# A change to a kernel

A Trainium2 kernel in raw Bass. Each change is traced through the code before it is run; then its result is given, and at the end why.

## The inputs

The reference program's inputs, by name, type and shape:

~~~text
x: float32 [128, 64, 128]
ctx_1024: float32 [128, 64, 128]
mask_BxSxS2_ik1: int32 [128, 64, 64]
L0_attn_Wqkv_w: float32 [384, 128]
L0_attn_Wqkv_b: float32 [384]
L0_attn_out_w: float32 [128, 128]
L0_attn_out_b: float32 [128]
L0_attn_distance_decay: float32 [1]
L0_xattn_Wq: float32 [128, 128]
L0_xattn_bq: float32 [128]
L0_xattn_Wk: float32 [32, 128]
L0_xattn_bk: float32 [32]
L0_xattn_Wv: float32 [32, 128]
L0_xattn_bv: float32 [32]
L0_xattn_Wo: float32 [128, 128]
L0_xattn_bo: float32 [128]
L0_xattn_ln_g: float32 [128]
L0_xattn_ln_b: float32 [128]
L0_ffn_router_w: float32 [8, 128]
L0_ffn_router_b: float32 [8]
L0_ffn_W: float32 [8, 128, 256]
L0_ffn_V: float32 [8, 128, 256]
L0_ffn_W_out: float32 [8, 256, 128]
L1_attn_Wq: float32 [128, 1024]
L1_attn_Wk: float32 [128, 1024]
L1_attn_Wv: float32 [128, 1024]
L1_attn_Wo: float32 [1024, 128]
L1_attn_bo: float32 [128]
L1_xattn_w_cq: float32 [128]
L1_xattn_b_cq: float32 []
L1_xattn_w_c: float32 [128]
L1_xattn_b_c: float32 []
L1_xattn_w_q: float32 [128]
L1_xattn_b_q: float32 []
L1_xattn_W_l: float32 [128, 512]
L1_xattn_b_l: float32 [128]
L1_ffn_wr: float32 [128, 8]
L1_ffn_br: float32 [8]
L1_ffn_w1: float32 [8, 128, 512]
L1_ffn_b1: float32 [8, 512]
L1_ffn_w2: float32 [8, 512, 128]
L1_ffn_b2: float32 [8, 128]
~~~

## The kernel

This version passes the check below. Parts that the changes do not touch are left out, as marked.

~~~python
from contextlib import ExitStack, contextmanager
import numpy as np
import concourse.bass as bass
from concourse import mybir
F32 = mybir.dt.float32
BF16 = mybir.dt.bfloat16
I32 = mybir.dt.int32
U32 = mybir.dt.uint32
ALU = mybir.AluOpType
ACT = mybir.ActivationFunctionType
AX = mybir.AxisListType
P = 128
# ... lines 13 to 51 left out
def late(t, n):
    return not isinstance(t, int) or t >= n
def has(t, tiles):
    return not isinstance(t, int) or 0 <= t < tiles
# ... lines 56 to 68 left out
class LoadedStats:
# ... lines 70 to 72 left out
    def sums(self, n):
# ... lines 74 to 80 left out
    def aggregate(self, n):
# ... lines 82 to 97 left out
    def step(self, n):
        if n < self.count:
            self.sums(n)
        if n:
            self.aggregate(n - 1)
# ... lines 103 to 186 left out
def small_head_attentions(nc, k):
    NT = k.tiles
# ... lines 189 to 192 left out
    with ExitStack() as c:
        def sb(n, shape, dt=F32):
            return c.enter_context(nc.sbuf_tensor(f"sa_{n}", shape, dt))
        def ps(n, shape):
            return c.enter_context(nc.psum_tensor(f"sa_{n}", shape, F32))
# ... lines 198 to 203 left out
        q_sb = sb("q", [P, 2, P])
# ... lines 205 to 225 left out
        ps_q = ps("ps_q", [P, 512])
# ... lines 227 to 235 left out
        gain_ps, shift_ps, score_ps = ps_q[:, P:2 * P], ps_q[:, 2 * P:3 * P], ps_q[:, 3 * P:3 * P + NE]
# ... lines 237 to 244 left out
        q_made, q_ready = sem("q_made"), sem("q_ready")
        kv_made, k_ready, v_ready, km_ready = sem("kv_made"), sem("k_ready"), sem("v_ready"), sem("km_ready")
        s_made, s_taken, mx_ready = sem("s_made"), sem("s_taken"), sem("mx_ready")
# ... lines 248 to 252 left out
        xb_ready, x_added, o_kept = sem("xb_ready"), sem("x_added"), sem("o_kept")
        summed, mv_ready = sem("summed"), sem("mv_ready")
        FOLDS = NT + 8
# ... lines 256 to 271 left out
        def is_cross(n, cross):
            return n >= NT if isinstance(n, int) else cross
# ... lines 274 to 276 left out
        def _(sp):
            def load_mask(g):
                if g >= 2:
                    sp.wait_ge(masks_made, g - 1)
                sp.dma_start(mask_in[:, g % 2], k.in_mask[g * GROUP:(g + 1) * GROUP].rearrange("n p s -> p n s"))\
                  .then_inc(mask_loaded[g % 2], 16)
            load_mask(0)
            load_mask(1)
            issue_loads(sp, k.later_loads, later_loaded)
            for g in range(2, NT // GROUP):
                load_mask(g)
            sp.wait_ge(zeroed, 1)
            for n in range(2 * NT // ZEROED):
                rows = k.choice_dram[n * ZEROED:(n + 1) * ZEROED].rearrange("n p c -> (n p) c")
                sp.dma_start(rows.rearrange("(q r) c -> q r c", q=P), zero_rows[:]).then_inc(zeros_stored, 16)
            for t in range(NT):
                if t >= 4:
                    sp.wait_ge(kv_made, NT + t - 3)
                sp.dma_start(ctx_t[:, t % 4, :], k.in_ctx_t[t]).then_inc(ctx_loaded[t % 4], 16)
            sp.wait_ge(later_loaded, 16 * len(k.later_loads))
            sp.wait_ge(zeros_stored, 16 * (2 * NT // ZEROED))
        @block.gpsimd
        def _(pool):
            pool.memset(v_quad[:], 0.0).then_inc(setup, 1)
            pool.memset(vbd[:], 0.0).then_inc(setup, 1)
            pool.memset(head_ones[:], 0.0).then_inc(setup, 1)
            pool.memset(mean_rows[:], 1.0 / P).then_inc(folds_begun, 1)
            pool.memset(zero_rows[:], 0.0).then_inc(zeroed, 1)
            pool.wait_ge(zeroed, 1)
            pool.wait_ge(setup, 3)
            for n in range(2):
                pool.memset(head_ones[0:SEQ, n, 2 * n], 1.0)
                pool.memset(head_ones[SEQ:P, n, 2 * n + 1], 1.0)
            pool.memset(vbd[0:SEQ, :, :, :, 0, D0:D0 + 1], 1.0)
            pool.memset(vbd[SEQ:P, :, :, :, 1, D0:D0 + 1], 1.0).then_inc(setup, 1)
            def subtract_max(n, t, v, cross):
                pool.wait_ge(mx_ready, n + 1)
                pool.tensor_tensor(sd[:, v % 4], sd[:, v % 4], mx[:, v % 4].unsqueeze(2).to_broadcast([P, H0, SEQ]),
                                   ALU.subtract).then_inc(sub_ready, 1)
            def split_heads(n, t, v, cross):
                pool.wait_ge(k_ready, n + 1)
                if late(n, 2):
                    pool.wait_ge(s_made, n - 1)
                pool.tensor_tensor(km[:, v % 2], bc(k_sb[:, v % 2], 1, GRP), k.head_mask[:].to_broadcast([P, GRP, P]),
                                   ALU.mult).then_inc(km_ready, 1)
            def add_bias(n, t, v, cross):
                if cross:
                    pool.wait_ge(o_ready, n + 1)
                    pool.tensor_tensor(k.o_all[:, t], o_sb[:, v % 2].rearrange("p h d -> p (h d)"), k.x_bv_rows[:],
                                       ALU.add).then_inc(o_kept, 1)
                else:
                    if late(n, 2):
                        pool.wait_ge(x_added, n - 1)
                    pool.tensor_tensor(xb[:, v % 2], k.x_res[:, t], k.a_bo[:], ALU.add).then_inc(xb_ready, 1)
            def scales(i):
                if 12 <= i < 16:
                    for part in ((0,), (1,), (2,), (3, 4))[i - 12]:
                        loaded_half(None).scales(pool, part)
                for begin, ready, tiles, mean_var, ln_scale, ln_shift, newton in (
                        (NT - 7, EARLY, slice(0, EARLY), k.mean_var, k.ln_scale, k.ln_shift, early_newton),
                        (NT + 9, NT, slice(EARLY, NT), k.mean_var, k.ln_scale, k.ln_shift, late_newton),
                        (ITEMS - 7, NT + EARLY, slice(0, EARLY), k.o_mean_var, k.o_scale, k.o_shift, o_newton)):
                    if begin <= i < begin + PARTS:
                        if i == begin:
                            pool.wait_ge(mv_ready, ready)
                        layer_norm_scales_part(pool, k, mean_var[:, tiles], ln_scale[:, tiles], ln_shift[:, tiles], newton,
                                               i - begin)
            def step(i, u, cross):
                for stage, behind in ((split_heads, 3), (add_bias, 8), (subtract_max, 4)):
                    n = i - behind
                    if has(n, ITEMS):
                        over = is_cross(n, cross)
                        stage(n, n - NT if over else n, (u - behind) % SLOTS, over)
                if isinstance(i, int):
                    scales(i)
            items(pool, step, 8)
        @block.tensor
        def _(pe):
            pe.wait_ge(setup, 4)
            def x_transpose(n, t, v, cross):
                pe.wait_ge(xn_ready, n + 1)
                if late(n, 1):
                    pe.wait_ge(xt_ready, n)
                pe.transpose(xt_ps, xn[:, v % 2], k.ident[:]).then_inc(xt_made, 1)
            def fold_means():
                pe.wait_ge(later_loaded, 16 * len(k.later_loads))
                pe.wait_ge(folds_begun, 1)
                pe.wait_ge(gained, 2)
                pe.matmul(gain_ps, mean_rows[:], gain[:], start=True, stop=True)
                pe.matmul(shift_ps, shift_rows[:], k.x_wo[:], start=True, stop=True)
                pe.matmul(score_ps, mean_rows[:], k.f0_rw[:], start=True, stop=True).then_inc(means_made, 1)
            def project(n, t, v, cross):
                wq, wk, wv = (k.x_wq, k.x_wk, k.x_wv) if cross else (k.a_wq, k.a_wk, k.a_wv)
                pe.wait_ge(xt_ready, n + 1)
                if late(n, 1):
                    pe.wait_ge(q_ready, n)
                if isinstance(n, int) and n == FOLDS:
                    fold_means()
                if isinstance(n, int) and n == FOLDS + 1:
                    pe.wait_ge(centred, 3)
                pe.matmul(ps_q[:, 0:P], wq[:], xt[:, v % 2], start=True, stop=True).then_inc(q_made, 1)
                if late(n, 1):
                    pe.wait_ge(v_ready, n)
                if cross:
                    pe.wait_ge(ctx_loaded[v % 4], 16 + 4 * (t - v % 4))
                kv = ctx_t[:, v % 4] if cross else xt[:, v % 2]
                pe.matmul(ps_kv[:, 0], wk[:], kv, start=True, stop=True)
                for b in range(2):
                    for half in range(2):
                        mm = pe.matmul(ps_kv[half * SEQ:(half + 1) * SEQ, 1 + b], kv[:, b * SEQ:(b + 1) * SEQ],
                                       wv[:, half], start=True, stop=True)
                mm.then_inc(kv_made, 1)
            def scores(n, t, v, cross):
                pe.wait_ge(q_ready, n + 1)
                pe.wait_ge(km_ready, n + 1)
                if late(n, 3):
                    pe.wait_ge(pt_ready, n - 2)
                if late(n, 1):
                    pe.wait_ge(s_taken, n)
                for g in range(H0 // GRP):
                    of = slice(g * GRP * D0, (g + 1) * GRP * D0)
                    for b in range(2):
                        rows = slice(b * SEQ, (b + 1) * SEQ)
                        mm = pe.matmul(s_ps[rows, g], q_sb[of, v % 2, rows], km[of, v % 2, :, rows],
                                       start=True, stop=True)
                mm.then_inc(s_made, 1)
            def p_transpose(n, t, v, cross):
                pe.wait_ge(p_ready, n + 1)
                if has(n + 2, ITEMS):
                    pe.wait_ge(half_taken, n + 3)
                else:
                    pe.wait_ge(pt_ready, n)
                flat = sd[:, v % 4].rearrange("p (n h) s -> p n (h s)", h=2)
                for m in range(PAIRS):
                    mm = pe.transpose(pt_ps[:, m], flat[:, m], k.ident[:])
                mm.then_inc(pt_made, 1)
            def values(n, t, v, cross):
                pe.wait_ge(pt_ready, n + 1)
                pe.wait_ge(v_ready, n + 1)
                if late(n, 1):
                    pe.wait_ge(o_ready, n)
                if not cross:
                    for heads in (v_quad, head_ones):
                        for b in range(2):
                            rows = slice(b * SEQ, (b + 1) * SEQ)
                            for odd in range(2):
                                for n2 in range(PAIRS // 2):
                                    of = slice(n2 * 4 * D0, (n2 + 1) * 4 * D0)
                                    if heads is v_quad:
                                        to, w = o_by_dim, v_quad[:, v, b * PAIRS // 2 + n2, 2 * odd:2 * odd + 2]\
                                            .rearrange("p q d -> p (q d)")
                                    else:
                                        to, w = total_by_dim, head_ones[:, odd].rearrange("p q d -> p (q d)")
                                    mm = pe.matmul(to[of, rows], w, pt[:, v % 2, 2 * n2 + odd, rows],
                                                   start=(odd == 0), stop=(odd == 1))
                    mm.then_inc(o_made, 1)
                    return
                for m in range(PAIRS):
                    for b in range(2):
                        rows = slice(b * SEQ, (b + 1) * SEQ)
                        mm = pe.matmul(o_ps[rows, 2 * m:2 * m + 2], pt[:, v % 2, m, rows], vbd[:, v, b, m],
                                       start=True, stop=True)
                mm.then_inc(o_made, 1)
            def out_project(n, t, v, cross):
                if cross:
                    return
                pe.wait_ge(ot_ready, n + 1)
                pe.wait_ge(xt_ready, n + 8)
                pe.matmul(y_ps, ot_sb[:, v % 2], k.a_wo[:], start=True, stop=True).then_inc(y_made, 1)
            def step(i, u, cross):
                for stage, behind in ((scores, 4), (project, 2), (x_transpose, 1), (p_transpose, 6),
                                      (out_project, 8), (values, 7)):
                    n = i - behind
                    if has(n, ITEMS):
                        over = is_cross(n, cross)
                        stage(n, n - NT if over else n, (u - behind) % SLOTS, over)
            items(pe, step, 8)
        @block.scalar
        def _(act):
            act.wait_ge(setup, 4)
            def normalise(n, t, v, cross):
                if late(n, 2):
                    act.wait_ge(xt_made, n - 1)
                act.activation(xn[:, v % 2], k.x_res[:, t], ACT.Identity, scale=k.ln_scale[:, bass.ds(t, 1)],
                               bias=k.ln_shift[:, bass.ds(t, 1)]).then_inc(xn_ready, 1)
            def x_copy(n, t, v, cross):
                act.wait_ge(xt_made, n + 1)
# ... lines 464 to 469 stand in the diff
                    act.wait_ge(km_ready, n - 1)
                act.activation(k_sb[:, v % 2], ps_kv[:, 0], ACT.Identity, bias=(k.x_bk if cross else k.a_bk)[:])\
                   .then_inc(k_ready, 1)
                if late(n, SLOTS):
                    act.wait_ge(o_made, n - SLOTS + 1)
                if cross:
                    act.copy(vbd[:, v, :, :, :, 0:D0], ps_kv[:, 1:3].rearrange("p b (n h d) -> p b n h d", h=2, d=D0))\
                       .then_inc(v_ready, 1)
                else:
                    act.copy(v_quad[:, v, :, 0:4:3], ps_kv[:, 1:3].rearrange("p b (n q x) -> p (b n) q x", q=2, x=2 * D0))\
                       .then_inc(v_ready, 1)
            def exponential(n, t, v, cross):
                act.wait_ge(sub_ready, n + 1)
                act.activation(sd[:, v % 4], sd[:, v % 4], ACT.Exp, scale=scale).then_inc(p_ready, 1)
            def p_copy(n, t, v, cross):
                act.wait_ge(pt_made, n + 1)
                if late(n, 2):
                    act.wait_ge(o_made, n - 1)
                act.copy(pt[:, v % 2], pt_ps).then_inc(pt_ready, 1)
            def o_copy(n, t, v, cross):
                if cross:
                    return
                act.wait_ge(o_ready, n + 1)
                if late(n, 2):
                    act.wait_ge(y_made, n - 1)
# ... lines 495 to 501 stand in the diff
                        over = is_cross(n, cross)
                        stage(n, n - NT if over else n, (u - behind) % SLOTS, over)
                if isinstance(i, int) and i == 2 * SLOTS - 1:
                    act.wait_ge(rest_newton, SCALED)
                if isinstance(i, int) and i == NT - 1:
                    act.wait_ge(early_newton, SCALED)
                if isinstance(i, int) and i == NT + 2 * SLOTS - 1:
                    act.wait_ge(late_newton, SCALED)
            items(act, step, 6)
        @block.vector
        def _(dve):
            def softmax(n, t, v, cross):
                dve.wait_ge(s_made, n + 1)
                if late(n, 4):
                    dve.wait_ge(pt_made, n - 3)
                if cross:
                    for g in range(H0 // GRP):
                        masked = dve.scalar_tensor_tensor(out=sd[:, v % 4, GRP * g:GRP * (g + 1)],
                                                          in0=bc(k.mask_all[:, t], 1, GRP), scalar=NEG,
                                                          in1=s_ps[:, g].rearrange("p (h s) -> p h s", s=SEQ),
                                                          op0=ALU.mult, op1=ALU.add)
                        if g == 1:
                            masked.then_inc(half_taken, 1)
                    masked.then_inc(s_taken, 1)
                else:
                    by_group = sd[:, v % 4].rearrange("p (g h) s -> p g (h s)", h=GRP)
                    decays = bc(decay_all[:].rearrange("p h s -> p (h s)"), 1, 2)
                    dve.tensor_tensor(by_group[:, 0:2], s_ps[:, 0:2], decays, ALU.mult).then_inc(half_taken, 1)
# ... lines 530 to 543 stand in the diff
                dve.tensor_tensor(k.x_bo_all[:], k.x_bo[:], shift_ps, ALU.add).then_inc(centred, 1)
                dve.tensor_tensor(k.f0_rw_centred[:], k.f0_rw[:], score_ps, ALU.subtract).then_inc(centred, 1)
            def divide(n, t, v, cross):
                dve.wait_ge(o_made, n + 1)
                if not cross:
                    dve.reciprocal(rec_by_dim[:], total_by_dim).then_inc(rec_ready, 1)
                    if late(n, 2):
                        dve.wait_ge(ot_ready, n - 1)
                    dve.wait_ge(rec_ready, n + 1)
                    dve.tensor_tensor(o_sb[:, v % 2].rearrange("p h d -> p (h d)"), o_by_dim, rec_by_dim[:], ALU.mult)\
                       .then_inc(o_ready, 1)
                    return
                dve.reciprocal(rec[:, v % 2], o_ps[:, :, D0]).then_inc(rec_ready, 1)
                if late(n, 2):
                    if is_cross(n - 2, cross):
                        dve.wait_ge(o_kept, t - 1)
                    else:
                        dve.wait_ge(ot_ready, n - 1)
                dve.wait_ge(rec_ready, n + 1)
                dve.tensor_tensor(o_sb[:, v % 2], o_ps[:, :, 0:D0], rec[:, v % 2].unsqueeze(2).to_broadcast([P, H0, D0]),
                                  ALU.mult).then_inc(o_ready, 1)
            def residual(n, t, v, cross):
                if not cross:
                    dve.wait_ge(xb_ready, n + 1)
                    dve.wait_ge(y_made, n + 1)
                    dve.tensor_tensor(k.x_res[:, t], y_ps, xb[:, v % 2], ALU.add).then_inc(x_added, 1)
            def sums(n, t, v, cross):
                if cross:
                    dve.wait_ge(o_kept, t + 1)
                else:
                    dve.wait_ge(x_added, n + 1)
                dve.bn_stats(halves[:, v], (k.o_all if cross else k.x_res)[:, t]).then_inc(summed, 1)
            def aggregate(n, t, v, cross):
                dve.wait_ge(summed, n + 1)
                dve.bn_aggr((k.o_mean_var if cross else k.mean_var)[:, t], halves[:, v]).then_inc(mv_ready, 1)
            def make_mask(i, u):
                dve.wait_ge(mask_loaded[u // GROUP], 16 + 2 * (i - u))
                dve.scalar_tensor_tensor(out=k.mask_all[:, bass.ds(i - 3, 4)], in0=mask_in[:, u // GROUP],
                                         scalar=0.0, in1=bc(k.future[:], 1, 4), op0=ALU.is_equal, op1=ALU.max)\
                   .then_inc(masks_made, 1)
            dve.tensor_scalar(decay_all[:], bc(k.decay[:], 1, GRP), 1.0, None, ALU.mult).then_inc(decay_ready, 1)
            dve.tensor_scalar(gain[:], k.x_wo[:], k.x_ln_g[:], None, ALU.mult).then_inc(gained, 1)
            dve.tensor_copy(shift_rows[:], k.x_ln_b[:].to_broadcast([P, P])).then_inc(gained, 1)
# ... lines 587 to 597 stand in the diff
                    rest.step(i - 3)
            for i in range(ITEMS + 9):
                step(i, i % SLOTS, None)
def project_and_score(nc, k):
    NT = k.tiles
    NG = NT // GROUP
    with ExitStack() as c:
        def sb(n, shape, dt=F32):
            return c.enter_context(nc.sbuf_tensor(f"xp_{n}", shape, dt))
        def banks(n):
            return [c.enter_context(nc.psum_tensor(f"xp_{n}{u}", [P, GROUP, P], F32)) for u in range(2)]
        new_sem = c.enter_context(stage_semaphores(nc))
        def sem(n):
            return new_sem(f"xp_{n}")
        ROWS = [P, 2, GROUP, P]
        ot, xb, xt = sb("ot", ROWS), sb("xb", ROWS), sb("xt", ROWS)
        halves = sb("halves", [P, NT, 6])
        ps_t, ps_y, ps_x, ps_l = banks("t"), banks("y"), banks("x"), banks("l")
        l_ps = [ps_l[u][:].rearrange("p n c -> p (n c)")[:, 0:GROUP * NE] for u in range(2)]
        ot_made, ot_ready, y_made = sem("ot_made"), sem("ot_ready"), sem("y_made")
        xb_ready, x_added, summed = sem("xb_ready"), sem("x_added"), sem("summed")
        xt_made, xt_ready, l_made, l_kept = sem("xt_made"), sem("xt_ready"), sem("l_made"), sem("l_kept")
        newton, from_halves, scored = sem("newton"), sem("from_halves"), sem("scored")
        o_newton = sem("o_newton")
        EARLY = 3 * NG // 4
        block = c.enter_context(nc.Block())
        def rows(g):
            return slice(g * GROUP, (g + 1) * GROUP)
        @block.gpsimd
        def _(pool):
            for g in range(NG):
                if g >= 2:
                    pool.wait_ge(x_added, g - 1)
                pool.tensor_tensor(xb[:, g % 2], k.x_res[:, rows(g)], bc(k.x_bo_all[:], 1, GROUP), ALU.add)\
                    .then_inc(xb_ready, 1)
                if 2 <= g < 2 + PARTS:
                    rest = slice(EARLY * GROUP, NT)
                    layer_norm_scales_part(pool, k, k.o_mean_var[:, rest], k.o_scale[:, rest], k.o_shift[:, rest], o_newton,
                                           g - 2)
        @block.tensor
        def _(pe):
            def o_transpose(g):
                if g >= 2:
                    pe.wait_ge(ot_ready, g - 1)
                for n in range(GROUP):
                    mm = pe.transpose(ps_t[g % 2][:, n], k.o_all[:, g * GROUP + n], k.ident[:])
                mm.then_inc(ot_made, 1)
            def project(g):
                pe.wait_ge(ot_ready, g + 1)
                if g >= 2:
                    pe.wait_ge(x_added, g - 1)
                for n in range(GROUP):
                    mm = pe.matmul(ps_y[g % 2][:, n], ot[:, g % 2, n], k.x_wo_centred[:], start=True, stop=True)
                mm.then_inc(y_made, 1)
            def x_transpose(g):
                pe.wait_ge(x_added, g + 1)
                if g >= 2:
                    pe.wait_ge(xt_ready, g - 1)
                for n in range(GROUP):
                    mm = pe.transpose(ps_x[g % 2][:, n], k.x_res[:, g * GROUP + n], k.ident[:])
                mm.then_inc(xt_made, 1)
            def score(g):
                pe.wait_ge(xt_ready, g + 1)
                if g >= 2:
                    pe.wait_ge(l_kept, g - 1)
                for n in range(GROUP):
                    mm = pe.matmul(l_ps[g % 2][:, n * NE:(n + 1) * NE], xt[:, g % 2, n], k.f0_rw_centred[:],
                                   start=True, stop=True)
                mm.then_inc(l_made, 1)
            for i in range(NG + 3):
                if i < NG:
                    o_transpose(i)
                if 2 <= i < NG + 2:
                    x_transpose(i - 2)
                if 1 <= i < NG + 1:
                    project(i - 1)
                if i >= 3:
                    score(i - 3)
        @block.scalar
        def _(act):
            def o_copy(g):
# ... lines 679 to 682 left out
            def x_copy(g):
# ... lines 684 to 690 left out
            for i in range(NG + 4):
                if i < NG:
                    o_copy(i)
                if 2 <= i < NG + 2:
                    x_copy(i - 2)
# ... lines 696 to 698 left out
        def _(dve):
            def residual(g):
# ... lines 701 to 708 left out
                op.then_inc(x_added, 1)
            def sums(g):
                dve.wait_ge(x_added, g + 1)
# ... lines 712 to 714 left out
            for g in range(NG):
                residual(g)
                sums(g)
# ... lines 718 to 721 left out
def finish_scores(dve, k, bias, scored):
# ... lines 723 to 725 left out
    dve.tensor_tensor(k.logits[:], k.logits[:], bc(bias[:], 1, k.tiles), ALU.add).then_inc(scored, 1)
def set_up(nc, k):
    NT = k.tiles
# ... lines 729 to 766 left out
def chosen_slots(nc, k, name, top, slots, xn_dram=None):
    NT = k.tiles
    NS = slots
    with ExitStack() as c:
        def sb(n, shape, dt=F32):
            return c.enter_context(nc.sbuf_tensor(f"{name}_{n}", shape, dt))
# ... lines 773 to 856 left out
        def _(act):
            if xn is not None:
                for g in range(half_groups):
                    if g >= RING:
                        act.wait_ge(act_stored[g % RING], 16 * (g // RING))
                    for n in range(GROUP):
                        t = (half_groups + g) * GROUP + n
                        op = act.activation(xn[:, 1, g % RING, n], k.x_res[:, t], ACT.Identity,
                                            scale=k.ln_scale[:, t:t + 1], bias=k.ln_shift[:, t:t + 1])
# ... lines 866 to 969 left out
def two_expert_ffn(nc, k):
    NT = k.tiles
    with ExitStack() as c:
        def sb(n, shape, dt=F32):
            return c.enter_context(nc.sbuf_tensor(f"m0_{n}", shape, dt))
# ... lines 975 to 1102 left out
def wide_head_attention(nc, k):
    NT = k.tiles
# ... lines 1105 to 1107 left out
    with ExitStack() as c:
        def sb(n, shape, dt=F32):
            return c.enter_context(nc.sbuf_tensor(f"wa_{n}", shape, dt))
        def ps(n, shape):
            return c.enter_context(nc.psum_tensor(f"wa_{n}", shape, F32))
# ... lines 1113 to 1118 left out
        cross = [sb(f"cross{n}", [P, 2, QUADS, P]) for n in range(2)]
# ... lines 1120 to 1139 left out
        near_sems, mid_sems, far_sems = ([sem(f"{part}_{n}") for n in ("sums", "ready", "newton")]
# ... lines 1141 to 1143 left out
        qk_made = [sem("q_made"), sem("k_made")]
# ... lines 1145 to 1149 left out
        s_made, mx_ready, s_taken, e_ready = sem("s_made"), sem("mx_ready"), sem("s_taken"), sem("e_ready")
# ... lines 1151 to 1155 left out
        y_made, xb_ready, x_added, summed = sem("y_made"), sem("xb_ready"), sem("x_added"), sem("summed")
# ... lines 1157 to 1172 left out
        def _(sp):
# ... lines 1174 to 1177 left out
            def move(n, t):
                sp.wait_ge(rotated[n], t + 1)
                if t >= 2:
                    sp.wait_ge(s_made, t - 1)
# ... lines 1182 to 1195 left out
        def _(pool):
            def rotate(n):
                def stage(t, v):
# ... lines 1199 to 1201 left out
                return stage
# ... lines 1203 to 1206 left out
            def divide(t, v):
# ... lines 1208 to 1210 left out
            def add_bias(t, v):
                if late(t, 2):
                    pool.wait_ge(x_added, t - 1)
                pool.tensor_tensor(xb[:, v % 2], k.x_res[:, t], k.l1_bo[:], ALU.add).then_inc(xb_ready, 1)
            def own_product(t, v):
                pool.wait_ge(x_added, t + 1)
# ... lines 1217 to 1224 left out
            def step(i, u):
                for stage, behind in ((rotate(1), 2), (divide, 4), (add_bias, 5), (rotate(0), 1), (subtract_max, 3),
                                      (own_product, 6)):
                    if stage is subtract_max and isinstance(i, int):
                        for g in weighed_in(i):
                            pair_up(g)
                    if has(i - behind, NT):
                        stage(i - behind, (u - behind) % 2)
                    if isinstance(i, int) and i in SCALES and stage is (subtract_max if i == 2 else add_bias):
# ... lines 1234 to 1239 left out
        def _(pe):
# ... lines 1241 to 1245 left out
            def project(n):
                def stage(i, t, v):
# ... lines 1248 to 1259 left out
                return stage
# ... lines 1261 to 1268 left out
            def scores(i, t, v):
# ... lines 1270 to 1282 left out
                mm.then_inc(s_made, 1)
# ... lines 1284 to 1291 left out
            def values(i, t, v):
                pe.wait_ge(pt_ready, t + 1)
                if late(t, 1):
                    pe.wait_ge(x_added, t)
# ... lines 1296 to 1313 left out
            def step(i, u):
                for stage, behind in ((project(0), 1), (out_project, 5), (x_transpose, 0), (scores, 3), (project(1), 1),
                                      (p_transpose, 4), (project_v, 2), (values, 4)):
                    if has(i - behind, NT):
                        stage(i, i - behind, (u - behind) % 4)
            pipeline(pe, NT, step, LAST, 4, 8)
        @block.scalar
        def _(act):
            def normalise(t, v):
                if late(t, 2):
                    act.wait_ge(xt_made, t - 1)
                act.activation(xn[:, v % 2], k.x_res[:, t], ACT.Identity, scale=k.ln_scale[:, bass.ds(t, 1)],
                               bias=k.ln_shift[:, bass.ds(t, 1)]).then_inc(xn_ready, 1)
            def x_copy(t, v):
# ... lines 1328 to 1336 left out
            def exponential(t, v):
                act.wait_ge(sub_ready, t + 1)
                act.activation(sd[:, v % 2], sd[:, v % 2], ACT.Exp, scale=scale).then_inc(e_ready, 1)
            def p_copy(t, v):
# ... lines 1341 to 1344 left out
            def o_copy(t, v):
# ... lines 1346 to 1358 left out
            def step(i, u):
                if isinstance(i, int) and i == GROUP:
                    act.wait_ge(near_sems[2], SCALED)
                if isinstance(i, int) and i == GROUP * (1 + NEAR):
                    act.wait_ge(mid_sems[2], SCALED)
                if isinstance(i, int) and i == GROUP * (1 + NEAR + MID) - 1:
                    act.wait_ge(far_sems[2], SCALED)
                for stage, behind in ((o_copy, 5), (v_copy, 3), (normalise, 0), (x_copy, 0), (p_copy, 4), (exponential, 3)):
                    if stage is p_copy and isinstance(i, int):
                        for g in weighed_in(i):
                            weigh(g)
                    if has(i - behind, NT):
                        stage(i - behind, (u - behind) % 4)
            pipeline(act, NT, step, LAST, 4, 40)
        @block.vector
        def _(dve):
            def rotate(n):
                def stage(t, v):
# ... lines 1377 to 1387 left out
                return stage
            def mask(t, v):
                dve.wait_ge(s_made, t + 1)
# ... lines 1391 to 1406 left out
            def residual(t, v):
                dve.wait_ge(xb_ready, t + 1)
                dve.wait_ge(y_made, t + 1)
                dve.tensor_tensor(k.x_res[:, t], ps_o[:, 0, 0], xb[:, v % 2], ALU.add).then_inc(x_added, 1)
                dve.wait_ge(x_added, t + 1)
# ... lines 1412 to 1425 left out
            def step(i, u):
                def when(stage, behind):
                    if has(i - behind, NT):
                        stage(i - behind, (u - behind) % 2)
                when(rotate(0), 1)
                if isinstance(i, int) and i in (1, 2):
                    combine(1 if i == 1 else 3)
                    near.sums(0 if i == 1 else 2)
                when(residual, 5)
                when(mask, 3)
                when(maximum, 3)
                if isinstance(i, int) and i == 2:
                    near.aggregate(1)
                    near.aggregate(2)
                when(rotate(1), 1)
                if isinstance(i, int) and i == 1:
                    combine(2)
                    near.sums(1)
                    near.aggregate(0)
                if isinstance(i, int):
# ... lines 1446 to 1449 left out
                if isinstance(i, int):
                    for g in summed_in(i):
                        part = mid if g <= NEAR + MID else far
                        n = g - part.first
                        part.sums(n)
                        part.aggregate(n)
# ... lines 1456 to 1458 left out
def context_scores(nc, k):
    NT = k.tiles
    NG = NT // GROUP
    with ExitStack() as c:
        def sb(n, shape, dt=F32):
            return c.enter_context(nc.sbuf_tensor(f"cs_{n}", shape, dt))
        def banks(n):
            return [c.enter_context(nc.psum_tensor(f"cs_{n}{u}", [P, 512], F32)) for u in range(2)]
# ... lines 1467 to 1481 left out
        s_made, mx_ready, e_ready = sem("s_made"), sem("mx_ready"), sem("e_ready")
# ... lines 1483 to 1491 left out
        def _(sp):
            for g in range(NG):
                if g >= 2:
                    sp.wait_ge(s_made, g - 1)
# ... lines 1496 to 1500 left out
        def _(pool):
# ... lines 1502 to 1506 left out
            for g in range(NG):
                pool.wait_ge(xt_ready, g + 1)
                if g >= 2:
                    pool.wait_ge(s_made, g - 1)
# ... lines 1511 to 1513 left out
        def _(pe):
# ... lines 1515 to 1522 left out
            def scores(g):
# ... lines 1524 to 1531 left out
                mm.then_inc(s_made, 1)
# ... lines 1533 to 1557 left out
        def _(act):
# ... lines 1559 to 1562 left out
            def exponentials(g):
# ... lines 1564 to 1566 left out
                for n in range(GROUP):
                    op = act.activation(e[:, g % 2, n], s_ps[g % 2][:, n], ACT.Exp, bias=neg_mx[:, g * GROUP + n:g * GROUP + n + 1],
                                        accum_out=total[:, g % 2, n:n + 1])
                op.then_inc(e_ready, 1)
            def x_copy(g):
                act.wait_ge(xt_made, g + 1)
                act.copy(k.xt_all[:, rows(g)].rearrange("p n c -> p (n c)"), ps_x[g % 2][:]).then_inc(xt_ready, 1)
            for i in range(NG + 4):
# ... lines 1575 to 1578 left out
                if i < NG:
                    x_copy(i)
        @block.vector
        def _(dve):
# ... lines 1583 to 1594 left out
            def maxima(g):
                dve.wait_ge(s_made, g + 1)
                dve.tensor_reduce(neg_mx[:, rows(g)], s_ps[g % 2], AX.X, ALU.max, negate=True).then_inc(mx_ready, 1)
            def divide(g):
# ... lines 1599 to 1616 left out
            for i in range(NG + 3):
# ... lines 1618 to 1622 left out
                if i >= 3:
                    divide(i - 3)
# ... lines 1625 to 1632 left out
def context_mix(nc, k):
    NT = k.tiles
    NG = NT // GROUP
    with ExitStack() as c:
        def sb(n, shape, dt=F32):
            return c.enter_context(nc.sbuf_tensor(f"cm_{n}", shape, dt))
        def pair_of_banks(n):
            return c.enter_context(nc.psum_tensor(f"cm_{n}", [P, 2, 512], F32))
# ... lines 1641 to 1655 left out
        ps_q = c.enter_context(nc.psum_tensor("cm_q", [P, 512], F32))
        ps_w = c.enter_context(nc.psum_tensor("cm_w", [P, 512], F32))
        ps_z = [pair_of_banks(f"z{u}") for u in range(2)]
        q_ps = ps_q[:, 0:2 * GROUP].rearrange("p (n b) -> p n b", b=2)
# ... lines 1660 to 1665 left out
        c_c2q_ready, c_q2c_ready, xb_ready, x_added = (sem(n) for n in ("c_c2q_ready", "c_q2c_ready", "xb_ready", "x_added"))
# ... lines 1667 to 1674 left out
        def _(sp):
# ... lines 1676 to 1683 left out
            def store(g):
                sp.wait_ge(x_added, g + 1)
# ... lines 1686 to 1701 left out
        def _(pool):
# ... lines 1703 to 1714 left out
            def add_bias(g):
                if g >= 2:
                    pool.wait_ge(x_added, g - 1)
# ... lines 1718 to 1727 left out
        def _(pe):
# ... lines 1729 to 1754 left out
            def mix(g):
                pe.wait_ge(c_c2q_ready, g + 1)
                pe.wait_ge(c_q2c_ready, g + 1)
                if g >= 2:
                    pe.wait_ge(x_added, g - 1)
# ... lines 1760 to 1791 left out
        def _(dve):
# ... lines 1793 to 1814 left out
            def by_mean(g):
# ... lines 1816 to 1821 left out
                mean = ps_q[:, 0:2 * GROUP] if g < k.first_groups else q2c[:, g % 2]
# ... lines 1823 to 1825 left out
            def residual(g):
                dve.wait_ge(xb_ready, g + 1)
                dve.wait_ge(z_made, g + 1)
                dve.tensor_tensor(by_pair(k.x_res[:, rows(g)]), z_ps[g % 2][:, :, :, 0:P], by_pair(xb[:, g % 2]), ALU.add)\
                   .then_inc(x_added, 1)
# ... lines 1831 to 1835 left out
            def sums(g):
# ... lines 1837 to 1839 left out
                dve.wait_ge(x_added, g + 1)
# ... lines 1841 to 1844 left out
            for i in range(NG + 2):
                if i >= 2:
                    residual(i - 2)
                    sums(i - 2)
# ... lines 1849 to 1858 left out
def one_expert_ffn(nc, k, out_rows):
    NT = k.tiles
# ... lines 1861 to 1864 left out
    with ExitStack() as c:
        def sb(n, shape, dt=F32):
            return c.enter_context(nc.sbuf_tensor(f"m1_{n}", shape, dt))
# ... lines 1868 to 1911 left out
        def _(pe):
# ... lines 1913 to 1932 left out
            def step(i, u):
                for stage, behind in ((transpose, 0), (hidden, 1), (output, 2)):
                    if has(i - behind, NS):
                        stage(i - behind, (u - behind) % DEEP)
            pipeline(pe, NS, step, 2, DEEP)
        @block.scalar
        def _(act):
            def x_copy(t, v):
# ... lines 1941 to 1944 left out
            def gelu(t, v):
# ... lines 1946 to 1948 left out
                for f in range(FF):
                    op = act.activation(hid[:, v % 2, f], ps_h[v % 2][:, f], ACT.Gelu, bias=b1[:, v % 4, f:f + 1])
                op.then_inc(hid_ready, 1)
            def step(i, u):
                for stage, behind in ((x_copy, 0), (gelu, 1)):
                    if has(i - behind, NS):
                        stage(i - behind, (u - behind) % DEEP)
# ... lines 1956 to 1991 left out
def build(nc, a):
    NT = a["x"].shape[0]
    k = Kept(NT)
    with ExitStack() as outer:
# ... lines 1996 to 2038 left out
        k.before = later("before", [P, P], BF16, src=a["before"])
# ... lines 2040 to 2080 left out
        with ExitStack() as moe0:
# ... lines 2082 to 2086 left out
            with ExitStack() as layer0:
# ... lines 2088 to 2093 left out
                k.a_bq, k.a_bk, k.a_bv, k.x_bq, k.x_bk, k.x_ln_g, k.x_ln_b = (
                    r0(n, [P, 1], src=a[n]) for n in ("a_bq", "a_bk", "a_bv", "x_bq", "x_bk", "x_ln_g", "x_ln_b"))
# ... lines 2096 to 2133 left out
def _layout(v):
    c, f, bf = np.ascontiguousarray, np.float32, mybir.dt.np(BF16)
    B = v["x"].shape[0]
    NT = B * SEQ // P
# ... lines 2138 to 2166 left out
    o["x_wq"], o["x_bq"] = v["L0_xattn_Wq"].T, v["L0_xattn_bq"].reshape(P, 1)
# ... lines 2168 to 2213 left out
    NT = a["x"].shape[0]
# ... lines 2215 to 2222 left out
~~~

## The check

Each version is built for the chip and then run in the instruction-level simulator with its race detector on. The run must end, and the outputs must be finite and agree with the reference within bounds. A version can fail by a data race, a semaphore race, a deadlock, NaN or inf, wrong values, a read of memory that it has not written, or a refusal by the build. The simulator fills memory that was never written with NaN and refuses most reads of bytes that still belong to an earlier tile.

## Change 1, to the kernel above

~~~diff
--- before.py
+++ after.py
@@ -464,6 +464,12 @@
                 if late(n, 2):
                     act.wait_ge(kv_made, n - 1)
                 act.copy(xt[:, v % 2], xt_ps).then_inc(xt_ready, 1)
+            def q_copy(n, t, v, cross):
+                act.wait_ge(q_made, n + 1)
+                if late(n, 2):
+                    act.wait_ge(s_made, n - 1)
+                act.activation(q_sb[:, v % 2], ps_q[:, 0:P], ACT.Identity, bias=(k.x_bq if cross else k.a_bq)[:])\
+                   .then_inc(q_ready, 1)
             def kv_copy(n, t, v, cross):
                 act.wait_ge(kv_made, n + 1)
                 if late(n, 2):
@@ -495,7 +501,7 @@
                 act.activation(ot_sb[:, v % 2], o_sb[:, v % 2].rearrange("p h d -> p (h d)"), ACT.Identity,
                                bias=k.a_bv[:]).then_inc(ot_ready, 1)
             def step(i, u, cross):
-                for stage, behind in ((exponential, 5), (o_copy, 8), (x_copy, 1), (kv_copy, 2), (p_copy, 6),
+                for stage, behind in ((exponential, 5), (o_copy, 8), (x_copy, 1), (q_copy, 2), (kv_copy, 2), (p_copy, 6),
                                       (normalise, 0)):
                     n = i - behind
                     if has(n, ITEMS):
@@ -530,14 +536,6 @@
                     dve.tensor_tensor(by_group[:, 2:4], s_ps[:, 2:4], decays, ALU.mult).then_inc(s_taken, 1)
                 dve.wait_ge(s_taken, n + 1)
                 dve.tensor_reduce(mx[:, v % 4], sd[:, v % 4], AX.X, ALU.max).then_inc(mx_ready, 1)
-            def q_copy(n, t, v, cross):
-                dve.wait_ge(q_made, n + 1)
-                if late(n, 2):
-                    dve.wait_ge(s_made, n - 1)
-                if isinstance(n, int) and n == FOLDS:
-                    keep_folds()
-                dve.tensor_scalar(q_sb[:, v % 2], ps_q[:, 0:P], (k.x_bq if cross else k.a_bq)[:], None, ALU.add)\
-                   .then_inc(q_ready, 1)
             def keep_folds():
                 dve.wait_ge(means_made, 1)
                 dve.tensor_tensor(k.x_wo_centred[:], gain[:], gain_ps, ALU.subtract).then_inc(centred, 1)
@@ -587,11 +585,13 @@
             dve.wait_ge(decay_ready, 1)
             rest = loaded_half(dve)
             def step(i, u, cross):
-                for stage, behind in ((aggregate, 9), (softmax, 4), (residual, 8), (sums, 8), (q_copy, 2), (divide, 7)):
+                for stage, behind in ((aggregate, 9), (softmax, 4), (residual, 8), (sums, 8), (divide, 7)):
                     n = i - behind
                     if has(n, ITEMS):
                         over = is_cross(n, cross)
                         stage(n, n - NT if over else n, (u - behind) % SLOTS, over)
+                if isinstance(i, int) and i == FOLDS + 2:
+                    keep_folds()
                 if u % 4 == 3 and (i < NT if isinstance(i, int) else not cross):
                     make_mask(i, u)
                 if isinstance(i, int) and 3 <= i <= 3 + rest.count:
~~~

### Trace

1. The diff, hunk by hunk.
- Hunk 1 adds `q_copy` on ACT: it waits for `q_made` and `s_made`, reads `ps_q[:, 0:P]`, writes `q_sb[:, v % 2]` and increments `q_ready`.
- Hunk 2 puts it in ACT's step between `x_copy` and `kv_copy`, behind 2.
- Hunk 3 deletes DVE's `q_copy` with its two waits, its `keep_folds()` call and its `q_ready` increment.
- Hunk 4 drops it from DVE's stages and calls `keep_folds()` after the stages at `i == FOLDS + 2`.

2. Operands. ACT reads fp32 PSUM and writes fp32 SBUF, with a `[P, 1]` bias from the same `r0` list as `a_bk` and `x_bk`, which ACT's `kv_copy` already uses. Identity plus bias equals the old add. Legal, same value.

3. `q_sb` reuse. For n=0,1 there is no wait. For n=2, `s_made` ≥ 1 means scores(0) has read slot 0. For the last n, `s_made` ≥ n-1 covers scores(n-2). PE reads `q_sb` after `q_ready` n+1. This closes.

4. Can ACT block? At ACT step i, q_copy(i-2) needs project(i-2) in PE step i. That needs x_copy(i-2) and q_copy(i-3), both ACT step i-1. Scores(i-4) before it needs `km_ready` from Pool step i-1. ACT's earlier x_copy(i-1) needs PE's x_transpose(i-1), which follows project(i-2). No cycle.

5. Can the fold block? PE fold_means runs in PE step FOLDS+2, and project(FOLDS+1) waits `centred` 3 in step FOLDS+3. DVE reaches `keep_folds` after divide(FOLDS-5), whose `o_made` comes from values in PE step FOLDS+2. With FOLDS = NT+8 this is step NT+10, inside DVE's Python range. No deadlock.

6. Bank of `ps_q` at the fold. `ps_q` is [P, 512] fp32, one 2 KiB bank. The q matmul of item FOLDS follows `means_made`; does it overlap keep_folds? The `o_made` wait in divide(FOLDS-5) follows that matmul in PE order, and the Trainium skill's TensorE page says matmuls complete in program order. PE is closed. But ACT's q_copy(FOLDS) now reads `ps_q[:, 0:P]` while DVE may read `gain_ps`, with no semaphore between them. The skill's PSUM page counts ScalarE read against VectorE read on one bank and quadrant as a collision. Whether the simulator flags two reads is not stated there.

7. What else did DVE's `q_ready` carry? DVE's old order was softmax, residual, sums, q_copy. So q_copy(n+6) in DVE step n+8 came after residual(n), which reads `y_ps`. PE's project(n+7) in step n+9 waited for that `q_ready` n+7 before x_transpose(n+8). Thus residual(n)'s read was ordered before the write of `xt_ps`.

8. Does that matter? `out_project(n)` has `pe.wait_ge(xt_ready, n + 8)`, although it uses neither `xt` nor `xt_ps`. It holds the `y_ps` write until ACT has read x_transpose(n+7). That wait has an evident purpose if `y_ps` and `xt_ps` share a bank; the allocation lines are left out.

9. Does another edge replace it? Take n=0: residual(0) is in DVE step 8, x_transpose(8) in PE step 9.
- Scores(5): `s_taken` 5 is softmax(4), before residual(0) in DVE step 8. `pt_ready` and `km_ready` come from older ACT and Pool work.
- Project(7): `xt_ready` 8, `v_ready` 7 and `q_ready` 7 all come from ACT now.
- x_transpose(8): `xn_ready` 9 is normalise(8), in ACT step 8, and `xt_ready` 8. ACT's o_copy(0) there waits `o_ready` 1, DVE step 7.
- Pool's add_bias at step 8 is for item 0 and has no `x_added` wait; at middle n it waits n-1, an older residual.
Divide(1), after residual(0), releases o_copy(1) in ACT step 9 and values(2) late in PE step 9, after x_transpose(8). Nothing orders the pair. The same holds at every middle n; at n = NT-1 it is residual(NT-1) against x_transpose(NT+7).

10. The same-bytes case: out_project(n) overwriting `y_ps` after residual(n-1). `ot_ready` n+1 follows divide(n), which follows residual(n-1) in DVE step n+7. This closes.

11. Forecast. Values, liveness and slots hold. The lost `q_ready` edge leaves a TensorE write to `xt_ps` unordered with DVE's `y_ps` read, in one bank on the evidence of the odd wait. The fold adds an unordered ACT and DVE read pair in `ps_q`. A PSUM bank conflict is the expected first failure; the unseen layout is the main doubt.

Verdict before the run: it fails with a data race (chance of passing: 13 in 100).

### Result

The version failed with a data race.

~~~text
PsumBankConflict: PSUM bank conflict (core 0): PE WRITE(sa_ps_y) and the earlier DVE READ(sa_ps_y) both use PSUM bank 7, partitions 0-31, and nothing orders them: the earlier instruction is DVE instruction #137 and engine PE is only synchronized with DVE instructions through #135.
Prior Instruction I-6975 : DVE TensorTensor wait:S[sa_y_made]>=1 out=[dt.float32@x_res_set:[[8192, 128], [1, 128]]] in=[dt.float32@sa_ps_y_set+128:[[512, 128], [1, 128]], dt.float32@sa_xb_set:[[256, 128], [1, 128]]] op=AluOpType.add  update:S[sa_x_added]++1
Current Instruction I-1495 :  PE Matmult wait:S[sa_xt_ready]>=8 out=[dt.float32@sa_ps_y_set+256:[[512, 128], [1, 128]]] in=[dt.float32@ident_set:[[128, 128], [1, 128]], dt.float32@sa_xn_set:[[256, 128], [1, 128]]] start_tensor_calc=True stop_tensor_calc=True is_transpose=True tile_size=(128, 128) tile_position=(0, 0)  update:S[sa_xt_made]++1
~~~

## Why change 1 failed

Another version passed the same check. Against the failing version:

~~~diff
--- before.py
+++ after.py
@@ -357,6 +357,8 @@
                 pe.wait_ge(xn_ready, n + 1)
                 if late(n, 1):
                     pe.wait_ge(xt_ready, n)
+                if late(n, 8) and (n < NT + 8 if isinstance(n, int) else not cross):
+                    pe.wait_ge(x_added, n - 7)
                 pe.transpose(xt_ps, xn[:, v % 2], k.ident[:]).then_inc(xt_made, 1)
             def fold_means():
                 pe.wait_ge(later_loaded, 16 * len(k.later_loads))
@@ -538,6 +540,7 @@
                 dve.tensor_reduce(mx[:, v % 4], sd[:, v % 4], AX.X, ALU.max).then_inc(mx_ready, 1)
             def keep_folds():
                 dve.wait_ge(means_made, 1)
+                dve.wait_ge(q_ready, FOLDS + 1)
                 dve.tensor_tensor(k.x_wo_centred[:], gain[:], gain_ps, ALU.subtract).then_inc(centred, 1)
                 dve.tensor_tensor(k.x_bo_all[:], k.x_bo[:], shift_ps, ALU.add).then_inc(centred, 1)
                 dve.tensor_tensor(k.f0_rw_centred[:], k.f0_rw[:], score_ps, ALU.subtract).then_inc(centred, 1)
~~~

`residual(0)` reads `y_ps` with `dve.wait_ge(y_made, n + 1)`. `x_transpose(8)` writes `xt_ps` after `xt_ready` 8. The message puts both inside `sa_ps_y`, at +128 and +256, in bank 7.

In the passing kernel DVE ran residual(0) and then `q_copy(6)` in step 8. Project(7) waited for `q_ready` 7 before x_transpose(8) on PE, so the read was ordered by accident. On ACT, `q_ready` no longer follows the residual. PE's newest DVE edge is then `s_taken` 5 from softmax(4). Two instructions later, past the `tensor_reduce`, comes the residual, which fits #135 against #137.

The rule comes from the message and the Trainium skill's PSUM page: engines must be ordered by bank and quadrant, even for disjoint columns.

`pe.wait_ge(x_added, n - 7)` gives 1 at n=8 and NT at n=NT+7, after which self-attention residuals end. That is a real cure. A chip would be harmed if the accesses overlap: the page reports PSUM_COLLISION and wrong read data.

`dve.wait_ge(q_ready, FOLDS + 1)` separately orders ACT's q_copy(FOLDS) read before DVE's fold reads in `ps_q`.

The trace in hindsight. The forecast was right. Step 9 decided it, naming residual(0) against x_transpose(8), the very pair in the message; step 7 named the lost `q_ready` edge. Step 8 rested on left-out allocation lines and inferred the shared bank from the odd `xt_ready` wait; the message settles that: both lie in `sa_ps_y`, bank 7. Step 6's second fault is absent from the passing version, which waits for `q_ready` FOLDS + 1. Whether the simulator flags two reads there stays open, not run; the skill page counts a ScalarE read against a VectorE read as a collision.

To carry over. When a stage with its semaphore increment moves to another engine, list every earlier access on the old engine that the increment also ordered, and check each against PSUM banks shared by unrelated names.
